# A change to a kernel

A Trainium2 kernel in raw Bass. Each change is traced through the code before it is run; then its result is given, and at the end why.

## The inputs

From the reference program:

~~~python
kernel_name = 'mk_vit_tower_d1_tok_img1024_r4_e19257'
~~~

The reference program's inputs, by name, type and shape:

~~~text
x: float32 [32, 3, 64, 64]
L0_tok_W: float32 [256, 768]
L0_tok_b: float32 [256]
L0_tok_pos_emb: float32 [16, 256]
L0_attn_W_kqv: float32 [256, 768]
L0_attn_b_kqv: float32 [768]
L0_attn_W_proj: float32 [256, 256]
L0_attn_b_proj: float32 [256]
L0_attn_slopes: float32 [16]
L0_ffn_fast_b: float32 [16, 16]
L0_ffn_w_fc: float32 [1024, 256]
L0_ffn_w_proj: float32 [256, 1024]
L0_ffn_u: float32 [1024, 16]
L0_ffn_v: float32 [16, 256]
L0_ffn_gate: float32 []
~~~

## The kernel

This version passes the check below. Parts that the changes do not touch are left out, as marked.

~~~python
from contextlib import ExitStack
import numpy as np
import concourse.bass as bass
from concourse import mybir
F32 = mybir.dt.float32
F32R = mybir.dt.float32r
BF16 = mybir.dt.bfloat16
ALU = mybir.AluOpType
ACT = mybir.ActivationFunctionType
AX = mybir.AxisListType
P = 128
IMAGES, CH, IMG, PATCH = 32, 3, 64, 16
SIDE = IMG // PATCH
S = SIDE * SIDE
TOK = IMAGES * S
FEAT = CH * PATCH * PATCH
E = 256
H, D = 16, 16
HID, RANK = 1024, 16
KF, KE, KH = FEAT // P, E // P, HID // P
HALVES = 2
HT = TOK // HALVES
BH = HT // P
BLOCKS = TOK // P
IPB = P // S
HPG = P // D
GRP = H // HPG
PAIR = 32
PAIRS_H = HT // PAIR
PPB = P // PAIR
IMG_H = HT // S
QUAD = 4
NEG_INF = -1e30
EPS = 1e-5
SCORES = GRP * IMG_H
FOLD = 4 * 2 * RANK
C_ID = 0
C_DUO = C_ID + P
C_QUAD = C_DUO + 2
C_REL = C_QUAD + QUAD
C_NEG = C_REL + S
C_IMG = C_NEG + S
C_SLOPE = C_IMG + 2
C_GATE = C_SLOPE + H
C_QB = C_GATE + 1
C_KB = C_QB + GRP
C_VB = C_KB + GRP
C_END = C_VB + GRP
def build_program(nc, head, pos, tail, consts, w_q, w_k, w_v, w_fc, w_mlp, w_proj, proj_bias, u_t0, v_t0,
                  out_t):
    with ExitStack() as ctx:
        def sb(name, shape, dt=F32):
            return ctx.enter_context(nc.sbuf_tensor(name, shape, dt))
        def sem(name):
            return ctx.enter_context(nc.semaphore(name))
        psum = ctx.enter_context(nc.psum_tensor("psum", [P, 8, 512], F32))
# ... lines 57 to 64 left out
        fc_sb = sb("fc_sb", [P, KH, E])
        mlp_sb = sb("mlp_sb", [P, KE, HID])
# ... lines 67 to 69 left out
        duo_mask = const_sb[:, C_DUO:C_DUO + 2]
# ... lines 71 to 78 left out
        v_bias = const_sb[:, C_VB:C_END]
# ... lines 80 to 92 left out
        mlp_sum = sb("mlp_sum", [P, KE])
        fc_scale = sb("fc_scale", [P, 4, KH])
        mlp_scale = sb("mlp_scale", [P, 3, KE])
        abs_junk = sb("abs_junk", [P, E], BF16)
        fc_tern = sb("fc_tern", [P, KH, E], BF16)
        mlp_tern = sb("mlp_tern", [P, KE, HID], BF16)
        fc_t = sb("fc_t", [P, KE, HID], F32R)
        mlp_t = sb("mlp_t", [P, KH, E], F32R)
        uf_sb = sb("uf_sb", [P, KH, RANK])
        u_scaled = sb("u_scaled", [P, KH, RANK])
        u_fold = sb("u_fold", [P, KH, 2, 2, 2, RANK], F32R)
        u_t = sb("u_t", [FOLD, HID], F32R)
        h1 = sb("h1", [P, BLOCKS, E])
        h2 = h1
        bn6 = sb("bn6", [P, 2, BLOCKS, 6])
        mv = sb("mv", [P, 2, BLOCKS, 2])
# ... lines 109 to 113 left out
        z2t_hi, z2t_lo = zt_hi, zt_lo
# ... lines 115 to 119 left out
        prob = sb("prob", [P, HALVES, SCORES, S])
        prob_n = sb("prob_n", [P, SCORES, 2, S])
        prob_t = sb("prob_t", [P, HALVES, 2, BH, HPG, PAIR])
        smax = sb("smax", [P, HALVES, SCORES])
        ssum = sb("ssum", [P, HALVES, SCORES])
        srec = sb("srec", [P, HALVES, SCORES])
        y_duo = sb("y_duo", [P, 2, GRP * BH, PPB, PAIR])
        yt = sb("yt", [P, HALVES, GRP, HT])
        h2_t = sb("h2_t", [P, HALVES, KE, HT])
        low_t = sb("low_t", [FOLD, HALVES, HT], F32R)
        RING = 3
        relu = head_sb[:, :, :].rearrange("p k t -> p (k t)")[:, 0:RING * 512].rearrange(
            "p (r a t) -> p r a t", r=RING, a=2)
# ... lines 133 to 144 left out
        y_ps = [psum[:, 0:4, 0:HT], psum[:, 4:8, 0:HT]]
        o_ps = [bank[b][:, 0:E] for b in (0, 1, 4, 5)]
        fct_ps = [bank[i][:, :].bitcast(BF16) for i in (6, 3)]
        ut_ps = [bank[4], bank[5]]
        mlpt_ps = [bank[i][:, :].bitcast(BF16) for i in (6, 7)]
        z2t_ps = [bank[2], bank[3]]
        h2t_ps = [bank[6], bank[6]]
        low_ps = [bank[1][:, 0:HT], bank[4][:, 0:HT]]
        FCB = [bank[i] for i in (0, 2, 1, 0, 5, 1, 2, 0)]
# ... lines 154 to 177 left out
        fc_summed_dve = sem("fc_summed_dve")
        fc_scaled = sem("fc_scaled")
        mlp_summed = sem("mlp_summed")
        mlp_scaled = sem("mlp_scaled")
        fc_cmp = sem("fc_cmp")
        fc_cmp_dve = sem("fc_cmp_dve")
        fc_ternary = sem("fc_ternary")
        mlp_cmp = sem("mlp_cmp")
        mlp_ternary = sem("mlp_ternary")
        fct_turned = sem("fct_turned")
        fct_ready = sem("fct_ready")
        mlpt_turned = sem("mlpt_turned")
        mlpt_ready = sem("mlpt_ready")
        uf_done, uf_copied = sem("uf_done"), sem("uf_copied")
        u_step = sem("u_step")
        ut_turned = sem("ut_turned")
        ut_ready = sem("ut_ready")
# ... lines 195 to 211 left out
        k_spread_dve = sem("k_spread_dve")
# ... lines 213 to 223 left out
        duo_ready = sem("duo_ready")
        yt_ready = sem("yt_ready")
# ... lines 226 to 228 left out
        var2 = sem("var2")
        std2 = sem("std2")
        rstd2 = sem("rstd2")
        z2_ready = sem("z2_ready")
        z2t_turned = sem("z2t_turned")
        z2t_hi_ready = sem("z2t_hi_ready")
        z2t_lo_ready = sem("z2t_lo_ready")
        h2t_turned = sem("h2t_turned")
        h2t_ready = sem("h2t_ready")
# ... lines 238 to 247 left out
        out_ready = sem("out_ready")
        block = ctx.enter_context(nc.Block())
        WARM_PRODUCTS = 14
        STEPS = KH // 2
        LAST = KF - 2
        Q, K, V = 0, 1, 2
        FC_DVE = 4
        FC_ACT = 3
        @block.sync
        def _(sp):
            for k in range(KF):
                if k == LAST:
                    sp.dma_start(pos_sb[:, :, :], pos).then_inc(pos_in, 16)
                sp.dma_start(head_sb[:, k, :], head[:, k, :]).then_inc(head_in[k], 16)
            sp.dma_start(tail_sb[:, 0, :, :], tail[:, 0, :, :]).then_inc(tail_in[0], 16)
            sp.dma_start(const_sb[:, :], consts).then_inc(const_in, 16)
            sp.dma_start(tail_sb[:, 1, :, :], tail[:, 1, :, :]).then_inc(tail_in[1], 16)
            sp.dma_start(kqv_sb[:, K, :, :], w_k).then_inc(k_in, 16)
            sp.dma_start(kqv_sb[:, Q, :, :], w_q).then_inc(q_in, 16)
            sp.dma_start(u_sb[:, :], u_t0).then_inc(small_in, 16)
            sp.dma_start(kqv_sb[:, V, :, :], w_v).then_inc(v_in, 16)
            for i in range(2):
                half = slice(i * KH // 2, (i + 1) * KH // 2)
                sp.dma_start(fc_sb[:, half, :], w_fc[:, half, :]).then_inc(fc_in[i], 16)
            sp.dma_start(proj_bias_sb[:, :], proj_bias.broadcast_to([P, E])).then_inc(proj_bias_in, 16)
            for o in range(KE):
                sp.dma_start(mlp_sb[:, o, :], w_mlp[:, o, :]).then_inc(mlp_in[o], 16)
            sp.dma_start(v_sb[:, :, :], v_t0).then_inc(v0_in, 16)
            sp.dma_start(proj_sb[:, :, :], w_proj).then_inc(proj_in, 16)
            for f in range(HALVES):
                for m in range(KE):
                    sp.wait_ge(out_ready, f * KE + m + 1)
                    sp.dma_start(out_t[m * P:(m + 1) * P, f * HT:(f + 1) * HT],
                                 out_sb[:, f, m, :]).then_inc(out_done, 16)
            sp.wait_ge(out_done, 16 * HALVES * KE)
        @block.tensor
        def _(pe):
            def embed(k, b):
                lhs = head_sb[:, k, b * P:(b + 1) * P] if b < BH else tail_sb[:, b - BH, k, :]
                return pe.matmul(tok_ps[b], lhs, head_sb[:, k, HT:HT + E], start=k == 0, stop=k == KF - 1)
            def turn(f, src, dst, ready, signal):
                for b in range(BH):
                    pe.wait_ge(ready, f * BH + b + 1)
                    for k in range(KE):
                        mm = pe.transpose(dst[:, k * HT + b * P:k * HT + (b + 1) * P],
                                          src[:, f * BH + b, k * P:(k + 1) * P], ident)
                mm.then_inc(signal, 1)
# ... lines 295 to 307 left out
            def query(f):
                qkv(f, Q, q_ps, q_w_hi, q_w_lo, q_done)
            def key(f):
                qkv(f, K, k_ps, k_w_hi, k_w_lo, k_done)
# ... lines 312 to 324 left out
            def score_bias(f):
                pe.wait_ge(alibi_step, 4)
                pe.wait_ge(identr_done, 1)
                for r in range(2):
                    for i, part in enumerate((alibi_hi, alibi_lo)):
                        bias = part[:, r * HPG:(r + 1) * HPG, :].rearrange("p (o h) s -> p o (h s)", o=1)
                        pe.matmul(s_ps[f][:, r, :], ident_r[:, :], bias.broadcast_to([P, BH, HPG * S]),
                                  start=i == 0, stop=False, skip_group_check=True)
            def scores(f):
                pe.wait_ge(q_copied, f + 1)
                pe.wait_ge(k_spread_act, f + 1)
                if f == 0:
                    pe.wait_ge(k_spread_dve, 1)
                pe.wait_ge(k_spread_pool, f + 1)
                for b in range(BH):
                    for g in range(GRP):
                        c = (b * GRP + g) * QUAD * S
                        for j in range(PPB):
                            n = b * PPB + j
                            for i in range(2):
                                for r in range(2):
                                    rows = slice(r * 64, (r + 1) * 64)
                                    mm = pe.matmul(
                                        s_ps[f][j * PAIR:(j + 1) * PAIR, r, c:c + QUAD * S],
                                        q_pad[rows, f, g * PAIRS_H + n, 2 * i:2 * i + 2, :],
                                        k_spread[rows, f, g * IMG_H + 2 * n + i, :, :],
                                        start=False, stop=True, skip_group_check=True)
                mm.then_inc(s_done, 1)
            def values(f):
                pe.wait_ge(v_copied, f + 1)
                for b in range(BH):
                    pe.wait_ge(pt_ready, f * BH + b + 1)
                    for g in range(GRP):
                        for i in range(QUAD):
                            r, h = divmod(2 * i, QUAD)
                            c = (g * BH + b) * 2 * PAIR
                            e = g * P + i * PAIR
                            for j in range(PPB):
                                keys = slice(j * PAIR, (j + 1) * PAIR)
                                mm = pe.matmul(y_ps[f][i * PAIR:(i + 1) * PAIR, j, c:c + 2 * PAIR],
                                               v_sb2[keys, f, b, e:e + PAIR],
                                               prob_t[keys, f, r, b, g * QUAD + h:g * QUAD + h + 2, :],
                                               start=True, stop=True)
                mm.then_inc(y_done, 1)
            def project(f):
                pe.wait_ge(proj_in, 16)
                pe.wait_ge(yt_ready, f + 1)
                for b in range(BH):
                    for g in range(GRP):
                        mm = pe.matmul(o_ps[f * BH + b], yt[:, f, g, b * P:(b + 1) * P], proj_sb[:, g, :],
                                       start=g == 0, stop=g == GRP - 1)
                    mm.then_inc(o_done, 1)
            def fold_u():
                pe.wait_ge(small_in, 16)
                for m in range(KH):
                    mm = pe.matmul(uf_ps[:, m * RANK:(m + 1) * RANK], u_sb[:, m * P:(m + 1) * P], u_sb[:, HID:HID + RANK],
                                   start=True, stop=True)
                mm.then_inc(uf_done, 1)
            def turn_u():
                pe.wait_ge(u_step, 6)
                for i in range(2):
                    for m in range(4):
                        mm = pe.transpose(ut_ps[i][:, m * P:(m + 1) * P],
                                          u_fold[:, 4 * i + m, :, :, :, :].bitcast(F32), ident)
                    mm.then_inc(ut_turned, 1)
            def turn_fc(i):
                pe.wait_ge(identbf_done, 1)
                pe.wait_ge(fc_ternary, KH // 2 * (i + 1))
                for k in range(KE):
                    for m in range(4):
                        c = (k * 4 + m) * P
                        mm = pe.transpose(fct_ps[i][:, c:c + P], fc_tern[:, 4 * i + m, k * P:(k + 1) * P],
                                          ident_bf[:, :])
                mm.then_inc(fct_turned, 1)
            def turn_mlp():
                pe.wait_ge(mlp_ternary, KE)
                for i in range(2):
                    for m in range(4):
                        for o in range(KE):
                            c = (m * KE + o) * P
                            mm = pe.transpose(mlpt_ps[i][:, c:c + P],
                                              mlp_tern[:, o, (4 * i + m) * P:(4 * i + m + 1) * P], ident_bf[:, :])
                    mm.then_inc(mlpt_turned, 1)
            def low_rank(f):
                pe.wait_ge(fold_step, 3)
                pe.wait_ge(z2t_hi_ready, f + 1)
                pe.wait_ge(z2t_lo_ready, f + 1)
                for k in range(KE):
                    for i, part in enumerate((z2t_hi, z2t_lo)):
                        mm = pe.matmul(low_ps[f], v_fold[:, k, :, :, :], part[f][:, k, :],
                                       start=k == 0 and i == 0, stop=k == KE - 1 and i == 1)
                mm.then_inc(low_done, 1)
            def hidden_main(f, j):
                n = f * STEPS + j
                pe.wait_ge(fct_ready, j // 2 + 1)
                for a in range(2):
                    m = 2 * j + a
                    for k in range(KE):
                        for i, part in enumerate((z2t_hi, z2t_lo)):
                            pe.matmul(FCB[n][:, a * HT:(a + 1) * HT], fc_t[:, k, m * P:(m + 1) * P],
                                      part[f][:, k, :], start=a == 0 and k == 0 and i == 0, stop=False,
                                      skip_group_check=True)
            def hidden_low(f, j):
                pe.wait_ge(ut_ready, 2)
                pe.wait_ge(low_ready, f + 1)
                n = f * STEPS + j
                for a in range(2):
                    m = 2 * j + a
                    mm = pe.matmul(FCB[n][:, a * HT:(a + 1) * HT], u_t[:, m * P:(m + 1) * P],
                                   low_t[:, f, :], start=False, stop=True, skip_group_check=True)
                mm.then_inc(fc_done, 1)
            def hidden(f, j):
                hidden_main(f, j)
                hidden_low(f, j)
            def mlp_out(f, j):
                n = f * STEPS + j
                pe.wait_ge(sq_hi_ready, n + 1)
                if f == 0:
                    pe.wait_ge(sq_lo_pool, j + 1)
                else:
                    pe.wait_ge(sq_lo_ready, j + 1)
                last = j == STEPS - 1
                order = [(a, m) for m in range(KE) for a in range(2)] if last else \
                    [(a, m) for a in range(2) for m in range(KE)]
                for a, m in order:
                    w = mlp_t[:, 2 * j + a, m * P:(m + 1) * P]
                    for i, part in enumerate((sq_hi, sq_lo)):
                        mm = pe.matmul(mlp_ps[f][m], w, part[:, n % RING, a, :],
                                       start=j == 0 and a == 0 and i == 0 and (m == 0 or f == 1),
                                       stop=last and a == 1 and i == 1, skip_group_check=True)
                    if last and a == 1 and m == 0:
                        mm.then_inc(mlp_tile, 1)
                mm.then_inc(mlp_step, 1)
# ... lines 458 to 499 left out
            pe.wait_ge(q_copied, 2)
            pe.wait_ge(v_copied, 1)
            values(0)
            pe.wait_ge(v_copied, 2)
            turn_fc(0)
            pe.wait_ge(shift_ready, 2)
            project(0)
            turn_u()
            pe.wait_ge(fct_ready, 1)
            pe.wait_ge(ut_ready, 2)
            pe.wait_ge(k_copied, 2)
            values(1)
            turn(0, z, z2t_ps[0], z2_ready, z2t_turned)
            turn_fc(1)
            low_rank(0)
            hidden_main(0, 0)
            hidden_main(0, 1)
            hidden_low(0, 0)
            hidden_low(0, 1)
            project(1)
            hidden(0, 2)
            turn_mlp()
            pe.wait_ge(relu_ready, 2)
            hidden(0, 3)
            pe.wait_ge(mlpt_ready, 1)
            turn(0, h2, h2t_ps[0], h2_ready, h2t_turned)
            pe.wait_ge(mlpt_ready, 2)
            mlp_out(0, 0)
            turn(1, z, z2t_ps[1], z2_ready, z2t_turned)
            mlp_out(0, 1)
            low_rank(1)
            pe.wait_ge(h2t_ready, 1)
            turn(1, h2, h2t_ps[1], h2_ready, h2t_turned)
            hidden(1, 0)
            mlp_out(0, 2)
            pe.wait_ge(relu_ready, 6)
            hidden(1, 1)
            mlp_out(0, 3)
            pe.wait_ge(h2t_ready, 2)
            hidden(1, 2)
            mlp_out(1, 0)
            pe.wait_ge(relu_ready, 8)
            hidden(1, 3)
            mlp_out(1, 1)
            mlp_out(1, 2)
            mlp_out(1, 3)
        @block.scalar
        def _(act):
            act.wait_ge(eps_set, 1)
            nc.scalar.activation(table_junk[:, :], eps_sb[:, :], ACT.Sqrt)
            def norm_std(b, which, var_ready, std_ready):
                act.wait_ge(var_ready, b + 1)
                nc.scalar.activation(std[:, which, b:b + 1], mv[:, which, b, 1:2], ACT.Sqrt,
                                     bias=eps_sb[:, 0:1]).then_inc(std_ready, 1)
            def weight_high(which, arrived, ready):
                act.wait_ge(arrived, 16)
                nc.scalar.activation(kqv_hi[:, which, :, :], kqv_sb[:, which, :, :], ACT.Copy).then_inc(ready, 1)
            def copy_out(dst, src, turned, count, ready):
                act.wait_ge(turned, count)
                nc.scalar.activation(dst, src, ACT.Copy).then_inc(ready, 1)
            def fc_sums(tiles):
                for m in tiles:
                    act.wait_ge(fc_in[m // (KH // 2)], 16)
                    if m > 0:
                        act.wait_ge(fc_summed, m)
                    nc.scalar.activation(abs_junk[:, :], fc_sb[:, m, :], ACT.Abs,
                                         accum_out=fc_sum[:, m:m + 1]).then_inc(fc_summed, 1)
            def mlp_sums(o):
                act.wait_ge(mlp_in[o], 16)
                if o > 0:
                    act.wait_ge(mlp_summed, o)
                nc.scalar.activation(mlp_tern[:, 0, :], mlp_sb[:, o, :], ACT.Abs,
                                     accum_out=mlp_sum[:, o:o + 1]).then_inc(mlp_summed, 1)
            def query_copy(f):
                act.wait_ge(const_in, 16)
                act.wait_ge(q_zero, 1)
                act.wait_ge(q_done, f + 1)
                for g in range(GRP):
                    src = q_ps[f][:, g * HT:(g + 1) * HT].rearrange("p (n i s) -> p n i s", i=2, s=S)
                    last = nc.scalar.activation(q_pad[:, f, g * PAIRS_H:(g + 1) * PAIRS_H, 0:4:3, :], src,
                                                ACT.Identity, bias=q_bias[:, g:g + 1])
                last.then_inc(q_copied, 1)
            def key_copy(f):
                act.wait_ge(k_done, f + 1)
                for g in range(GRP):
                    last = nc.scalar.activation(k_sb[:, f, g, :], k_ps[f][:, g * HT:(g + 1) * HT],
                                                ACT.Identity, bias=k_bias[:, g:g + 1])
                last.then_inc(k_copied, 1)
            def key_spread(f, heads):
                act.wait_ge(k_copied, f + 1)
                src = k_sb[:, f, :, :].rearrange("p g (n s) -> p (g n) s", s=S)
                for h in heads:
                    last = nc.scalar.activation(k_spread[:, f, :, h, :], src, ACT.Copy, scale=quad_mask[:, h:h + 1])
                last.then_inc(k_spread_act, 1)
            def exponentials(f):
                act.wait_ge(shift_ready, f + 1)
                nc.scalar.activation(prob[:, f, :, :], shifted[:, f, :, :], ACT.Exp,
                                     scale=float(D) ** -0.5).then_inc(prob_ready, 1)
            def value_copy(f):
                act.wait_ge(v_done, f + 1)
                nc.scalar.activation(v_sb2[:, f, :, :], v_ps[f].rearrange("p (b e) -> p b e", b=BH),
                                     ACT.Copy).then_inc(v_copied, 1)
            def duo_rows(f):
                act.wait_ge(y_done, f + 1)
                if f > 0:
                    act.wait_ge(yt_ready, f)
                src = y_ps[f].rearrange("p j (c h q) -> p j c h q", h=2, q=PAIR)
                for h in range(2):
                    nc.scalar.activation(y_duo[:, h, :, :, :].rearrange("p c j q -> p j c q"),
                                         src[:, :, :, h, :], ACT.Copy,
                                         scale=duo_mask[:, h:h + 1]).then_inc(duo_ready, 1)
            norm_std(0, 0, var1, std1)
            norm_std(1, 0, var1, std1)
            weight_high(K, k_in, k_w_hi)
            weight_high(Q, q_in, q_w_hi)
            copy_out(zt_hi[0][:, :, :], zt_ps[0][:, :], zt_turned, 1, zt_hi_ready)
            norm_std(2, 0, var1, std1)
            weight_high(V, v_in, v_w_hi)
            copy_out(uf_sb[:, :, :], uf_ps.rearrange("p (m r) -> p m r", r=RANK), uf_done, 1, uf_copied)
            fc_sums(range(0, FC_ACT))
            key_spread(0, (0,))
            query_copy(0)
            norm_std(3, 0, var1, std1)
            nc.scalar.activation(table_junk[:, :], eps_sb[:, :], ACT.Exp)
            copy_out(zt_hi[1][:, :, :], zt_ps[1][:, :], zt_turned, 2, zt_hi_ready)
            exponentials(0)
            value_copy(0)
            key_copy(1)
            key_spread(1, (0, 1))
            query_copy(1)
            mlp_sums(0)
            value_copy(1)
            mlp_sums(1)
            exponentials(1)
            duo_rows(0)
            fct = [fct_ps[i].rearrange("p (k c) -> p k c", k=KE) for i in range(2)]
            copy_out(fc_t[:, :, 0:512], fct[0], fct_turned, 1, fct_ready)
            nc.scalar.activation(table_junk[:, :], eps_sb[:, :], ACT.Sqrt)
            norm_std(0, 1, var2, std2)
            norm_std(1, 1, var2, std2)
            for i in range(2):
                copy_out(u_t[:, i * 512:(i + 1) * 512], ut_ps[i], ut_turned, i + 1, ut_ready)
            duo_rows(1)
            copy_out(z2t_hi[0][:, :, :], z2t_ps[0][:, :], z2t_turned, 1, z2t_hi_ready)
            copy_out(fc_t[:, :, 512:1024], fct[1], fct_turned, 2, fct_ready)
            def low_high(f):
                act.wait_ge(low_done, f + 1)
                nc.scalar.activation(low_t[:, f, :], low_ps[f], ACT.Copy).then_inc(low_hi_ready, 1)
            def squares(n):
                f, j = divmod(n, STEPS)
                free = n - RING
                if free >= STEPS:
                    act.wait_ge(sq_ready, free - STEPS + 1)
                elif free >= 0:
                    act.wait_ge(sq_pool, free + 1)
                act.wait_ge(fc_done, n + 1)
                for a in range(2):
                    m = 2 * j + a
                    nc.scalar.activation(relu[:, n % RING, a, :], FCB[n][:, a * HT:(a + 1) * HT],
                                         ACT.Relu, scale=fc_scale[:, 0, m:m + 1]).then_inc(relu_ready, 1)
                if n >= RING:
                    act.wait_ge(mlp_step, n - RING + 1)
                act.wait_ge(relu_ready, 2 * n + 2)
                nc.scalar.activation(sq_hi[:, n % RING, :, :], relu[:, n % RING, :, :],
                                     ACT.Square).then_inc(sq_hi_ready, 1)
            low_high(0)
            squares(0)
            squares(1)
            for i in range(2):
                copy_out(mlp_t[:, 4 * i:4 * i + 4, :], mlpt_ps[i], mlpt_turned, i + 1, mlpt_ready)
            norm_std(2, 1, var2, std2)
            norm_std(3, 1, var2, std2)
            squares(2)
            copy_out(h2_t[:, 0, :, :], h2t_ps[0][:, :], h2t_turned, 1, h2t_ready)
            squares(3)
            copy_out(z2t_hi[1][:, :, :], z2t_ps[1][:, :], z2t_turned, 2, z2t_hi_ready)
            low_high(1)
            copy_out(h2_t[:, 1, :, :], h2t_ps[1][:, :], h2t_turned, 2, h2t_ready)
            for n in range(STEPS, HALVES * STEPS):
                squares(n)
        @block.vector
        def _(dve):
            dve.memset(warm[:, :], 0.0).then_inc(warm_set, 1)
            dve.memset(eps_sb[:, :], EPS).then_inc(eps_set, 1)
            def fc_sums(tiles):
                dve.wait_ge(fc_in[1], 16)
                dve.tensor_reduce(fc_sum[:, tiles], fc_sb[:, tiles, :], AX.X, ALU.add,
                                  apply_absolute_value=True).then_inc(fc_summed_dve, 1)
            def scales(sums, scale, n, length, summed, scaled):
                dve.wait_ge(summed, n)
                dve.tensor_scalar(scale[:, 0, :], sums[:, :], 1.0 / length, EPS, ALU.mult,
                                  ALU.max).then_inc(scaled, 1)
                dve.wait_ge(scaled, 1)
                dve.tensor_scalar(scale[:, 1, :], scale[:, 0, :], 0.5, None, ALU.mult).then_inc(scaled, 1)
                dve.tensor_scalar(scale[:, 2, :], scale[:, 0, :], -0.5, None, ALU.mult).then_inc(scaled, 1)
            def fc_below(tiles):
                dve.wait_ge(fc_scaled, 3)
                for m in tiles:
                    dve.tensor_scalar(fc_tern[:, m, :], fc_sb[:, m, :], fc_scale[:, 2, m:m + 1], None,
                                      ALU.is_lt).then_inc(fc_cmp_dve, 1)
            def ternary(w, scale, tern, m, cmp, count, ready):
                dve.wait_ge(cmp, count)
                dve.scalar_tensor_tensor(tern[:, m, :], w[:, m, :], scale[:, 1, m:m + 1], tern[:, m, :],
                                         ALU.is_gt, ALU.subtract).then_inc(ready, 1)
            def fc_ternaries(tiles):
                for m in tiles:
                    if m < FC_DVE:
                        ternary(fc_sb, fc_scale, fc_tern, m, fc_cmp_dve, m + 1, fc_ternary)
                    else:
                        ternary(fc_sb, fc_scale, fc_tern, m, fc_cmp, m - FC_DVE + 1, fc_ternary)
# ... lines 710 to 716 left out
            def normalise(b, which, hidden_state, std_sem, rstd_sem, z_sem):
                dve.wait_ge(std_sem, b + 1)
                dve.reciprocal(rstd[:, which, b:b + 1], std[:, which, b:b + 1]).then_inc(rstd_sem, 1)
                dve.wait_ge(rstd_sem, b + 1)
                dve.tensor_scalar(z[:, b, :], hidden_state[:, b, :], mv[:, which, b, 0:1], rstd[:, which, b:b + 1],
                                  ALU.subtract, ALU.mult).then_inc(z_sem, 1)
            def stats1(b):
                stats(b, 0, h1, tok_ps[b], posb, tok_done, h1_ready, bn1, var1)
            def normalise1(b):
                normalise(b, 0, h1, std1, rstd1, z1_ready)
            def stats2(b):
                dve.wait_ge(residual_ready, b // BH + 1)
                stats(b, 1, h2, o_ps[b], h1[:, b, :], o_done, h2_ready, bn2, var2)
            def normalise2(b):
                normalise(b, 1, h2, std2, rstd2, z2_ready)
            def low_part(dst, src, hi, count, hi_ready, signal):
                dve.wait_ge(hi_ready, count)
                dve.tensor_tensor(dst, src, hi.bitcast(F32), ALU.subtract).then_inc(signal, 1)
            def zt_low(f):
                low_part(zt_lo[f][:, :, :], zt_ps[f][:, :].rearrange("p (k t) -> p k t", k=KE), zt_hi[f][:, :, :],
                         f + 1, zt_hi_ready, zt_lo_ready)
            def z2t_low(f):
                low_part(z2t_lo[f][:, :, :], z2t_ps[f][:, :].rearrange("p (k t) -> p k t", k=KE),
                         z2t_hi[f][:, :, :], f + 1, z2t_hi_ready, z2t_lo_ready)
            def key_copy(f):
                dve.wait_ge(k_done, f + 1)
                dve.tensor_tensor(k_sb[:, f, :, :], k_ps[f].rearrange("p (g t) -> p g t", g=GRP),
                                  k_bias.rearrange("p (g o) -> p g o", o=1).broadcast_to([P, GRP, HT]),
                                  ALU.add).then_inc(k_copied, 1)
            def key_spread(f, heads):
                dve.wait_ge(k_copied, f + 1)
                src = k_sb[:, f, :, :].rearrange("p g (n s) -> p (g n) s", s=S)
                for h in heads:
                    last = dve.tensor_scalar(k_spread[:, f, :, h, :], src, quad_mask[:, h:h + 1], None, ALU.mult)
                last.then_inc(k_spread_dve, 1)
            def per_row(t, f):
                return t[:, f, :].rearrange("p (n o) -> p n o", o=1).broadcast_to([P, SCORES, S])
            def softmax_shift(f):
                dve.wait_ge(s_done, f + 1)
                rows_ = s_ps[f].rearrange("p r (n s) -> p r n s", s=S)
                max_ = smax[:, f, :].rearrange("p (r n o) -> p r n o", r=2, o=1)
                dve.tensor_reduce(max_[:, :, :, 0], rows_, AX.X, ALU.max).then_inc(max_ready, 1)
                dve.wait_ge(max_ready, f + 1)
                dve.tensor_tensor(shifted[:, f, :, :].rearrange("p (r n) s -> p r n s", r=2), rows_,
                                  max_.broadcast_to([P, 2, SCORES // 2, S]), ALU.subtract).then_inc(shift_ready, 1)
            def softmax_sum(f):
                dve.wait_ge(prob_ready, f + 1)
                dve.tensor_reduce(ssum[:, f, :], prob[:, f, :, :], AX.X, ALU.add).then_inc(sum_ready, 1)
                dve.wait_ge(sum_ready, f + 1)
                dve.reciprocal(srec[:, f, :], ssum[:, f, :]).then_inc(recip_ready, 1)
            def softmax_divide(f):
                dve.wait_ge(recip_ready, f + 1)
                if f > 0:
                    dve.wait_ge(pt_ready, BH * f)
                for i in range(2):
                    dve.scalar_tensor_tensor(prob_n[:, :, i, :], prob[:, f, :, :], img_mask[:, i:i + 1],
                                             per_row(srec, f), ALU.mult, ALU.mult).then_inc(norm_ready, 1)
                dve.wait_ge(norm_ready, 2 * f + 2)
                src = prob_n[:, :, :, :].rearrange("p (r b h) i s -> p r b h (i s)", r=2, b=BH)
                for b in range(BH):
                    dve.transpose(prob_t[:, f, :, b, :, :], src[:, :, b, :, :]).then_inc(pt_ready, 1)
            def rows_sum(f):
                dve.wait_ge(duo_ready, 2 * f + 2)
                for g in range(GRP):
                    even, odd = (y_duo[:, h, g * BH:(g + 1) * BH, :, :].rearrange("p c j q -> p (c j q)")
                                 for h in range(2))
                    last = dve.scalar_tensor_tensor(yt[:, f, g, :], even, v_bias[:, g:g + 1], odd, ALU.add, ALU.add)
                last.then_inc(yt_ready, 1)
            def low_rank_factors():
                dve.wait_ge(uf_copied, 1)
                dve.wait_ge(fc_scaled, 1)
                dve.reciprocal(fc_scale[:, 3, :], fc_scale[:, 0, :]).then_inc(u_step, 1)
                dve.wait_ge(u_step, 1)
                recip = fc_scale[:, 3, :].rearrange("p (m o) -> p m o", o=1).broadcast_to([P, KH, RANK])
                dve.scalar_tensor_tensor(u_scaled[:, :, :], uf_sb[:, :, :], gate, recip,
                                         ALU.mult, ALU.mult).then_inc(u_step, 1)
            def low_low(f):
                dve.wait_ge(low_hi_ready, f + 1)
                rows = slice(FOLD // 2, FOLD)
                dve.tensor_tensor(low_t[rows, f, :], low_ps[f][rows, :], low_t[rows, f, :].bitcast(F32),
                                  ALU.subtract).then_inc(low_ready, 1)
            def result(f, m):
                if f == 1 and m == 0:
# ... lines 800 to 805 left out
            def square(n):
                r = n % RING
                dve.wait_ge(relu_ready, 2 * n + 2)
                if n - RING < STEPS:
                    dve.wait_ge(sq_lo_pool, n - RING + 1)
                dve.tensor_tensor(sq[:, r, :, :], relu[:, r, :, :], relu[:, r, :, :], ALU.mult).then_inc(sq_ready, 1)
            def square_low(n):
                r = n % RING
                dve.wait_ge(mlp_step, n - RING + 1)
                dve.wait_ge(sq_ready, n - STEPS + 1)
                low_part(sq_lo[:, r, :, :], sq[:, r, :, :], sq_hi[:, r, :, :], n + 1, sq_hi_ready, sq_lo_ready)
            dve.wait_ge(posb_done, 1)
# ... lines 818 to 825 left out
            key_spread(0, (2, 3))
            fc_sums(slice(FC_ACT, KH))
            stats1(3)
            dve.wait_ge(fc_summed_dve, 1)
            scales(fc_sum, fc_scale, FC_ACT, E, fc_summed, fc_scaled)
            normalise1(3)
            softmax_shift(0)
            zt_low(1)
            softmax_sum(0)
            softmax_divide(0)
            fc_below(range(0, FC_DVE))
            fc_ternaries(range(0, 4))
            low_rank_factors()
            softmax_shift(1)
            scales(mlp_sum, mlp_scale, KE, HID, mlp_summed, mlp_scaled)
            softmax_sum(1)
            softmax_divide(1)
            rows_sum(0)
            fc_ternaries(range(4, KH))
            stats2(0)
            stats2(1)
            normalise2(0)
            normalise2(1)
            z2t_low(0)
            rows_sum(1)
            low_low(0)
            ternary(mlp_sb, mlp_scale, mlp_tern, 0, mlp_cmp, 1, mlp_ternary)
            ternary(mlp_sb, mlp_scale, mlp_tern, 1, mlp_cmp, 2, mlp_ternary)
            stats2(2)
            stats2(3)
            normalise2(2)
            normalise2(3)
            z2t_low(1)
            low_low(1)
            for n in range(STEPS, HALVES * STEPS):
                square(n)
                square_low(n)
                if n == HALVES * STEPS - 2:
                    result(0, 0)
# ... lines 865 to 868 left out
        def _(pool):
            pool.memset(q_pad[:, :, :, :, :], 0.0).then_inc(q_zero, 1)
            pool.wait_ge(pos_in, 16)
            pool.tensor_tensor(posb, pos_sb[:, 0, :], pos_sb[:, 1, :], ALU.add).then_inc(posb_done, 1)
            def bias_tables():
                pool.wait_ge(const_in, 16)
# ... lines 875 to 888 left out
            def weight_low(which, hi_ready, signal):
                pool.wait_ge(hi_ready, 1)
                pool.tensor_tensor(kqv_lo[:, which, :, :], kqv_sb[:, which, :, :],
                                   kqv_hi[:, which, :, :].bitcast(F32), ALU.subtract).then_inc(signal, 1)
# ... lines 893 to 896 left out
            def residual(f):
                pool.wait_ge(proj_bias_in, 16)
                pool.wait_ge(z1_ready, BH * (f + 1))
                rows_ = h1[:, f * BH:(f + 1) * BH, :]
                pool.tensor_tensor(rows_, rows_, proj_bias_sb[:, :].rearrange("p (o e) -> p o e", o=1).broadcast_to(
                    [P, BH, E]), ALU.add).then_inc(residual_ready, 1)
            def key_spread(f, heads):
                pool.wait_ge(k_copied, f + 1)
                src = k_sb[:, f, :, :].rearrange("p g (n s) -> p (g n) s", s=S)
                for h in heads:
                    last = pool.tensor_scalar(k_spread[:, f, :, h, :], src, quad_mask[:, h:h + 1], 1.0,
                                              ALU.mult, ALU.mult)
                last.then_inc(k_spread_pool, 1)
            def square(n):
                r = n % RING
                pool.wait_ge(relu_ready, 2 * n + 2)
                if n >= RING:
                    pool.wait_ge(sq_lo_pool, n - RING + 1)
                pool.tensor_tensor(sq[:, r, :, :], relu[:, r, :, :], relu[:, r, :, :],
                                   ALU.mult).then_inc(sq_pool, 1)
                pool.wait_ge(sq_pool, n + 1)
                pool.wait_ge(sq_hi_ready, n + 1)
                if n >= RING:
                    pool.wait_ge(mlp_step, n - RING + 1)
                pool.tensor_tensor(sq_lo[:, r, :, :], sq[:, r, :, :], sq_hi[:, r, :, :].bitcast(F32),
                                   ALU.subtract).then_inc(sq_lo_pool, 1)
            def below(w, scale, dst, tiles, scaled, signal):
                pool.wait_ge(scaled, 3)
                for m in tiles:
                    pool.tensor_scalar(dst[:, m, :], w[:, m, :], scale[:, 2, m:m + 1], None,
                                       ALU.is_lt).then_inc(signal, 1)
            def value_factors():
                pool.wait_ge(v0_in, 16)
                hi, lo = v_fold[:, :, 0, 0, :], v_fold[:, :, 0, 1, :]
                pool.tensor_scalar(hi, v_sb[:, :, :], 1.0, 1.0, ALU.mult, ALU.mult).then_inc(fold_step, 1)
                pool.wait_ge(fold_step, 1)
                pool.tensor_tensor(lo, v_sb[:, :, :], hi.bitcast(F32), ALU.subtract).then_inc(fold_step, 1)
                pool.wait_ge(fold_step, 2)
                for i in range(1, 4):
                    last = pool.tensor_scalar(v_fold[:, :, i, :, :], v_fold[:, :, 0, :, :].bitcast(F32), 1.0, 1.0,
                                              ALU.mult, ALU.mult)
                last.then_inc(fold_step, 1)
            def hidden_factors():
                hi, lo = u_fold[:, :, 0, 0, 0, :], u_fold[:, :, 0, 1, 0, :]
                pool.wait_ge(u_step, 2)
                pool.tensor_scalar(hi, u_scaled[:, :, :], 1.0, 1.0, ALU.mult, ALU.mult).then_inc(u_step, 1)
                pool.wait_ge(u_step, 3)
                pool.tensor_tensor(lo, u_scaled[:, :, :], hi.bitcast(F32), ALU.subtract).then_inc(u_step, 1)
                pool.wait_ge(u_step, 4)
                pool.tensor_scalar(u_fold[:, :, 0, :, 1, :], u_fold[:, :, 0, :, 0, :].bitcast(F32), 1.0, 1.0,
                                   ALU.mult, ALU.mult).then_inc(u_step, 1)
                pool.wait_ge(u_step, 5)
                pool.tensor_scalar(u_fold[:, :, 1, :, :, :].rearrange("p m a b r -> p m (a b r)"),
                                   u_fold[:, :, 0, :, :, :].rearrange("p m a b r -> p m (a b r)").bitcast(F32),
                                   1.0, 1.0, ALU.mult, ALU.mult).then_inc(u_step, 1)
            key_spread(0, (1,))
            weight_low(V, v_w_hi, v_w_lo)
            residual(0)
            below(fc_sb, fc_scale, fc_tern, range(FC_DVE, KH), fc_scaled, fc_cmp)
            key_spread(1, (2, 3))
            residual(1)
            hidden_factors()
            below(mlp_sb, mlp_scale, mlp_tern, range(KE), mlp_scaled, mlp_cmp)
            value_factors()
            for n in range(STEPS):
                square(n)
def shape_constants():
    p = np.arange(P)
    key, query = np.arange(S)[None, :], (p % S)[:, None]
    seen = key <= query
    c = np.zeros((P, C_END), np.float32)
    c[:, C_ID:C_ID + P] = np.eye(P)
    c[:, C_DUO:C_DUO + 2] = p[:, None] // D % 2 == np.arange(2)[None, :]
    c[:, C_QUAD:C_QUAD + QUAD] = p[:, None] // D % QUAD == np.arange(QUAD)[None, :]
    c[:, C_IMG:C_IMG + 2] = p[:, None] // S % 2 == np.arange(2)[None, :]
    c[:, C_REL:C_REL + S] = D ** 0.5 * np.where(seen, key - query, 0)
    c[:, C_NEG:C_NEG + S] = np.where(seen, 0.0, D ** 0.5 * NEG_INF)
    return c
def kernel(x, L0_tok_W, L0_tok_b, L0_tok_pos_emb, L0_attn_W_kqv, L0_attn_b_kqv, L0_attn_W_proj,
# ... lines 976 to 980 left out
    def by_partition(w):
        return w.reshape(-1, P, w.shape[-1]).transpose(1, 0, 2)
# ... lines 983 to 992 left out
    arrays = {
        "head": np.concatenate([x_t[:, :, 0:HT], by_partition(a(L0_tok_W).T)], axis=2),
        "pos": np.stack([np.tile(a(L0_tok_pos_emb), (IPB, 1)), np.tile(a(L0_tok_b), (P, 1))], axis=1),
# ... lines 996 to 1007 left out
    args = {n: nc.dram_tensor(n, t.shape, mybir.dt.from_np(t.dtype), kind="ExternalInput").ap()
            for n, t in arrays.items()}
    out_t = nc.dram_tensor("out_t", (E, TOK), F32, kind="ExternalOutput").ap()
# ... lines 1011 to 1014 left out
~~~

## The check

Each version is built for the chip and then run in the instruction-level simulator with its race detector on. The run must end, and the outputs must be finite and agree with the reference within bounds. A version can fail by a data race, a semaphore race, a deadlock, NaN or inf, wrong values, a read of memory that it has not written, or a refusal by the build. The simulator fills memory that was never written with NaN and refuses most reads of bytes that still belong to an earlier tile.

## Change 1, to the kernel above

~~~diff
--- before.py
+++ after.py
@@ -99,6 +99,7 @@
         fc_t = sb("fc_t", [P, KE, HID], F32R)
         mlp_t = sb("mlp_t", [P, KH, E], F32R)
         uf_sb = sb("uf_sb", [P, KH, RANK])
+        fc_above = sb("fc_above", [P, E], BF16)
         u_scaled = sb("u_scaled", [P, KH, RANK])
         u_fold = sb("u_fold", [P, KH, 2, 2, 2, RANK], F32R)
         u_t = sb("u_t", [FOLD, HID], F32R)
@@ -123,7 +124,7 @@
         smax = sb("smax", [P, HALVES, SCORES])
         ssum = sb("ssum", [P, HALVES, SCORES])
         srec = sb("srec", [P, HALVES, SCORES])
-        y_duo = sb("y_duo", [P, 2, GRP * BH, PPB, PAIR])
+        y_duo = sb("y_duo", [P, 2, GRP, BH, PPB, PAIR])
         yt = sb("yt", [P, HALVES, GRP, HT])
         h2_t = sb("h2_t", [P, HALVES, KE, HT])
         low_t = sb("low_t", [FOLD, HALVES, HT], F32R)
@@ -181,7 +182,8 @@
         mlp_scaled = sem("mlp_scaled")
         fc_cmp = sem("fc_cmp")
         fc_cmp_dve = sem("fc_cmp_dve")
-        fc_ternary = sem("fc_ternary")
+        fc_ternary, fc_ternary_pool = sem("fc_ternary"), sem("fc_ternary_pool")
+        above_step = sem("above_step")
         mlp_cmp = sem("mlp_cmp")
         mlp_ternary = sem("mlp_ternary")
         fct_turned = sem("fct_turned")
@@ -251,7 +253,7 @@
         STEPS = KH // 2
         LAST = KF - 2
         Q, K, V = 0, 1, 2
-        FC_DVE = 4
+        FC_DVE, FC_POOL = 4, 6
         FC_ACT = 3
         @block.sync
         def _(sp):
@@ -333,8 +335,7 @@
             def scores(f):
                 pe.wait_ge(q_copied, f + 1)
                 pe.wait_ge(k_spread_act, f + 1)
-                if f == 0:
-                    pe.wait_ge(k_spread_dve, 1)
+                pe.wait_ge(k_spread_dve, f + 1)
                 pe.wait_ge(k_spread_pool, f + 1)
                 for b in range(BH):
                     for g in range(GRP):
@@ -389,7 +390,9 @@
                     mm.then_inc(ut_turned, 1)
             def turn_fc(i):
                 pe.wait_ge(identbf_done, 1)
-                pe.wait_ge(fc_ternary, KH // 2 * (i + 1))
+                pe.wait_ge(fc_ternary, (FC_DVE, FC_POOL)[i])
+                if i == 1:
+                    pe.wait_ge(fc_ternary_pool, KH - FC_POOL)
                 for k in range(KE):
                     for m in range(4):
                         c = (k * 4 + m) * P
@@ -503,43 +506,45 @@
             pe.wait_ge(v_copied, 2)
             turn_fc(0)
             pe.wait_ge(shift_ready, 2)
+            turn_u()
+            pe.wait_ge(duo_ready, 3)
+            turn_fc(1)
             project(0)
-            turn_u()
             pe.wait_ge(fct_ready, 1)
             pe.wait_ge(ut_ready, 2)
             pe.wait_ge(k_copied, 2)
             values(1)
             turn(0, z, z2t_ps[0], z2_ready, z2t_turned)
-            turn_fc(1)
+            project(1)
             low_rank(0)
             hidden_main(0, 0)
             hidden_main(0, 1)
             hidden_low(0, 0)
             hidden_low(0, 1)
-            project(1)
             hidden(0, 2)
-            turn_mlp()
+            pe.wait_ge(fct_ready, 2)
+            turn(1, z, z2t_ps[1], z2_ready, z2t_turned)
             pe.wait_ge(relu_ready, 2)
             hidden(0, 3)
+            turn_mlp()
             pe.wait_ge(mlpt_ready, 1)
             turn(0, h2, h2t_ps[0], h2_ready, h2t_turned)
+            low_rank(1)
             pe.wait_ge(mlpt_ready, 2)
             mlp_out(0, 0)
-            turn(1, z, z2t_ps[1], z2_ready, z2t_turned)
+            hidden(1, 0)
             mlp_out(0, 1)
-            low_rank(1)
             pe.wait_ge(h2t_ready, 1)
             turn(1, h2, h2t_ps[1], h2_ready, h2t_turned)
-            hidden(1, 0)
-            mlp_out(0, 2)
             pe.wait_ge(relu_ready, 6)
             hidden(1, 1)
+            mlp_out(0, 2)
+            hidden(1, 2)
             mlp_out(0, 3)
-            pe.wait_ge(h2t_ready, 2)
-            hidden(1, 2)
-            mlp_out(1, 0)
             pe.wait_ge(relu_ready, 8)
             hidden(1, 3)
+            pe.wait_ge(h2t_ready, 2)
+            mlp_out(1, 0)
             mlp_out(1, 1)
             mlp_out(1, 2)
             mlp_out(1, 3)
@@ -603,11 +608,14 @@
                 act.wait_ge(y_done, f + 1)
                 if f > 0:
                     act.wait_ge(yt_ready, f)
+                src = y_ps[f].rearrange("p j (g b h q) -> p g j b h q", g=GRP, h=2, q=PAIR)
+                dst = y_duo[:, :, :, :, :, :].rearrange("p h g b j q -> p h g j b q")
+                for g in range(GRP):
+                    nc.scalar.activation(dst[:, 0, g], src[:, g, :, :, 0, :], ACT.Identity, scale=duo_mask[:, 0:1],
+                                         bias=v_bias[:, g:g + 1]).then_inc(duo_ready, 1)
                 src = y_ps[f].rearrange("p j (c h q) -> p j c h q", h=2, q=PAIR)
-                for h in range(2):
-                    nc.scalar.activation(y_duo[:, h, :, :, :].rearrange("p c j q -> p j c q"),
-                                         src[:, :, :, h, :], ACT.Copy,
-                                         scale=duo_mask[:, h:h + 1]).then_inc(duo_ready, 1)
+                dst = y_duo[:, 1, :, :, :, :].rearrange("p g b j q -> p j (g b) q")
+                nc.scalar.activation(dst, src[:, :, :, 1, :], ACT.Copy, scale=duo_mask[:, 1:2]).then_inc(duo_ready, 1)
             norm_std(0, 0, var1, std1)
             norm_std(1, 0, var1, std1)
             weight_high(K, k_in, k_w_hi)
@@ -619,29 +627,29 @@
             fc_sums(range(0, FC_ACT))
             key_spread(0, (0,))
             query_copy(0)
+            mlp_sums(0)
             norm_std(3, 0, var1, std1)
             nc.scalar.activation(table_junk[:, :], eps_sb[:, :], ACT.Exp)
             copy_out(zt_hi[1][:, :, :], zt_ps[1][:, :], zt_turned, 2, zt_hi_ready)
             exponentials(0)
             value_copy(0)
+            mlp_sums(1)
             key_copy(1)
             key_spread(1, (0, 1))
             query_copy(1)
-            mlp_sums(0)
             value_copy(1)
-            mlp_sums(1)
             exponentials(1)
             duo_rows(0)
             fct = [fct_ps[i].rearrange("p (k c) -> p k c", k=KE) for i in range(2)]
             copy_out(fc_t[:, :, 0:512], fct[0], fct_turned, 1, fct_ready)
+            for i in range(2):
+                copy_out(u_t[:, i * 512:(i + 1) * 512], ut_ps[i], ut_turned, i + 1, ut_ready)
+            copy_out(fc_t[:, :, 512:1024], fct[1], fct_turned, 2, fct_ready)
             nc.scalar.activation(table_junk[:, :], eps_sb[:, :], ACT.Sqrt)
             norm_std(0, 1, var2, std2)
             norm_std(1, 1, var2, std2)
-            for i in range(2):
-                copy_out(u_t[:, i * 512:(i + 1) * 512], ut_ps[i], ut_turned, i + 1, ut_ready)
             duo_rows(1)
             copy_out(z2t_hi[0][:, :, :], z2t_ps[0][:, :], z2t_turned, 1, z2t_hi_ready)
-            copy_out(fc_t[:, :, 512:1024], fct[1], fct_turned, 2, fct_ready)
             def low_high(f):
                 act.wait_ge(low_done, f + 1)
                 nc.scalar.activation(low_t[:, f, :], low_ps[f], ACT.Copy).then_inc(low_hi_ready, 1)
@@ -664,18 +672,19 @@
                                      ACT.Square).then_inc(sq_hi_ready, 1)
             low_high(0)
             squares(0)
+            norm_std(2, 1, var2, std2)
+            norm_std(3, 1, var2, std2)
             squares(1)
+            copy_out(z2t_hi[1][:, :, :], z2t_ps[1][:, :], z2t_turned, 2, z2t_hi_ready)
+            squares(2)
             for i in range(2):
                 copy_out(mlp_t[:, 4 * i:4 * i + 4, :], mlpt_ps[i], mlpt_turned, i + 1, mlpt_ready)
-            norm_std(2, 1, var2, std2)
-            norm_std(3, 1, var2, std2)
-            squares(2)
+            low_high(1)
+            squares(3)
             copy_out(h2_t[:, 0, :, :], h2t_ps[0][:, :], h2t_turned, 1, h2t_ready)
-            squares(3)
-            copy_out(z2t_hi[1][:, :, :], z2t_ps[1][:, :], z2t_turned, 2, z2t_hi_ready)
-            low_high(1)
+            squares(4)
             copy_out(h2_t[:, 1, :, :], h2t_ps[1][:, :], h2t_turned, 2, h2t_ready)
-            for n in range(STEPS, HALVES * STEPS):
+            for n in range(STEPS + 1, HALVES * STEPS):
                 squares(n)
         @block.vector
         def _(dve):
@@ -775,13 +784,6 @@
                 src = prob_n[:, :, :, :].rearrange("p (r b h) i s -> p r b h (i s)", r=2, b=BH)
                 for b in range(BH):
                     dve.transpose(prob_t[:, f, :, b, :, :], src[:, :, b, :, :]).then_inc(pt_ready, 1)
-            def rows_sum(f):
-                dve.wait_ge(duo_ready, 2 * f + 2)
-                for g in range(GRP):
-                    even, odd = (y_duo[:, h, g * BH:(g + 1) * BH, :, :].rearrange("p c j q -> p (c j q)")
-                                 for h in range(2))
-                    last = dve.scalar_tensor_tensor(yt[:, f, g, :], even, v_bias[:, g:g + 1], odd, ALU.add, ALU.add)
-                last.then_inc(yt_ready, 1)
             def low_rank_factors():
                 dve.wait_ge(uf_copied, 1)
                 dve.wait_ge(fc_scaled, 1)
@@ -829,32 +831,31 @@
             dve.wait_ge(fc_summed_dve, 1)
             scales(fc_sum, fc_scale, FC_ACT, E, fc_summed, fc_scaled)
             normalise1(3)
+            low_rank_factors()
             softmax_shift(0)
             zt_low(1)
             softmax_sum(0)
             softmax_divide(0)
+            scales(mlp_sum, mlp_scale, KE, HID, mlp_summed, mlp_scaled)
+            key_spread(1, (3,))
             fc_below(range(0, FC_DVE))
             fc_ternaries(range(0, 4))
-            low_rank_factors()
             softmax_shift(1)
-            scales(mlp_sum, mlp_scale, KE, HID, mlp_summed, mlp_scaled)
+            fc_ternaries(range(4, FC_POOL))
             softmax_sum(1)
             softmax_divide(1)
-            rows_sum(0)
-            fc_ternaries(range(4, KH))
             stats2(0)
             stats2(1)
             normalise2(0)
             normalise2(1)
+            ternary(mlp_sb, mlp_scale, mlp_tern, 0, mlp_cmp, 1, mlp_ternary)
             z2t_low(0)
-            rows_sum(1)
-            low_low(0)
-            ternary(mlp_sb, mlp_scale, mlp_tern, 0, mlp_cmp, 1, mlp_ternary)
-            ternary(mlp_sb, mlp_scale, mlp_tern, 1, mlp_cmp, 2, mlp_ternary)
             stats2(2)
             stats2(3)
+            low_low(0)
             normalise2(2)
             normalise2(3)
+            ternary(mlp_sb, mlp_scale, mlp_tern, 1, mlp_cmp, 2, mlp_ternary)
             z2t_low(1)
             low_low(1)
             for n in range(STEPS, HALVES * STEPS):
@@ -936,6 +937,20 @@
                     last = pool.tensor_scalar(v_fold[:, :, i, :, :], v_fold[:, :, 0, :, :].bitcast(F32), 1.0, 1.0,
                                               ALU.mult, ALU.mult)
                 last.then_inc(fold_step, 1)
+            def rows_sum(f):
+                pool.wait_ge(duo_ready, 3 * f + 3)
+                even, odd = (y_duo[:, h, :, :, :, :].rearrange("p g b j q -> p (g b j q)") for h in range(2))
+                pool.tensor_tensor(yt[:, f, :, :].rearrange("p g t -> p (g t)"), even, odd,
+                                   ALU.add).then_inc(yt_ready, 1)
+            def fc_ternaries(tiles):
+                for m in tiles:
+                    pool.tensor_scalar(fc_above[:, :], fc_sb[:, m, :], fc_scale[:, 1, m:m + 1], None,
+                                       ALU.is_gt).then_inc(above_step, 1)
+                    pool.wait_ge(above_step, m - FC_POOL + 1)
+                    pool.wait_ge(fc_cmp, m - FC_DVE + 1)
+                    pool.tensor_tensor(fc_tern[:, m, :], fc_above[:, :], fc_tern[:, m, :],
+                                       ALU.subtract).then_inc(fc_ternary_pool, 1)
+                    pool.wait_ge(fc_ternary_pool, m - FC_POOL + 1)
             def hidden_factors():
                 hi, lo = u_fold[:, :, 0, 0, 0, :], u_fold[:, :, 0, 1, 0, :]
                 pool.wait_ge(u_step, 2)
@@ -951,13 +966,17 @@
                                    1.0, 1.0, ALU.mult, ALU.mult).then_inc(u_step, 1)
             key_spread(0, (1,))
             weight_low(V, v_w_hi, v_w_lo)
+            below(fc_sb, fc_scale, fc_tern, range(FC_DVE, KH), fc_scaled, fc_cmp)
+            hidden_factors()
+            key_spread(1, (2,))
+            fc_ternaries(range(FC_POOL, KH))
+            below(mlp_sb, mlp_scale, mlp_tern, range(1), mlp_scaled, mlp_cmp)
             residual(0)
-            below(fc_sb, fc_scale, fc_tern, range(FC_DVE, KH), fc_scaled, fc_cmp)
-            key_spread(1, (2, 3))
+            rows_sum(0)
+            below(mlp_sb, mlp_scale, mlp_tern, range(1, 2), mlp_scaled, mlp_cmp)
+            value_factors()
             residual(1)
-            hidden_factors()
-            below(mlp_sb, mlp_scale, mlp_tern, range(KE), mlp_scaled, mlp_cmp)
-            value_factors()
+            rows_sum(1)
             for n in range(STEPS):
                 square(n)
 def shape_constants():
~~~

### Trace

1. The diff, hunk by hunk.
 - `fc_above` [P, 256] BF16 is new, 512 bytes per partition.
 - `y_duo` becomes [P, 2, 2, 2, 4, 32], with the same bytes.
 - Semaphores `fc_ternary_pool` and `above_step` are new; `FC_POOL` = 6.
 - `scores` waits `k_spread_dve` f + 1.
 - `turn_fc` splits its wait.
 - The PE order changes: `turn_u` and `turn_fc(1)` before `project(0)`, `project(1)` before `low_rank(0)`, `turn(1, z, ...)` and `low_rank(1)` earlier, `turn_mlp` later, the second half's hidden products earlier.
 - `duo_rows` makes three increments and adds `v_bias`.
 - The ACT order changes: `mlp_sums`, the `u_t` and `fc_t` copies, `norm_std`, `squares`.
 - `rows_sum` leaves DVE for Pool.
 - The DVE order changes, with head 3 of `key_spread(1)` now on DVE.
 - Pool gains `rows_sum` and `fc_ternaries`, in a new order.

2. Ternary tiles. DVE does m = 0..5 and Pool 6, 7. `turn_fc(0)` waits `fc_ternary` 4; `turn_fc(1)` waits 6 and `fc_ternary_pool` 8 - 6 = 2. For tiles 4 and 5 DVE waits `fc_cmp` 1 and 2. Pool at m = 6 writes `fc_above`, waits `above_step` 1 and `fc_cmp` 3, subtracts, then waits `fc_ternary_pool` 1; at m = 7 the values are 2, 4, 2. Can m = 7 overwrite `fc_above` while the subtract still reads it? The last wait excludes it. Scale row 1 is covered for Pool by `pool.wait_ge(scaled, 3)` in `below`. The value is above minus below, as before. The operands are SBUF only, legal for Pool. Nothing is left open here.

3. Key spread for f = 1: ACT heads (0, 1), Pool 2, DVE 3, so all four are written. `k_spread_dve` rises to 1 and then 2 from DVE alone. PE waits for 2, which replaces the unwritten-head danger.

4. `duo_rows` shapes. `y_ps[f]` is [P, 4, 256] and 256 = g2 · b2 · h2 · q32; `values` writes at `c = (g * BH + b) * 2 * PAIR`, which matches (g b h q). `src[:, g, :, :, 0, :]` is [P, 4, 2, 32], and `dst[:, 0, g]` is (j, b, q) = [P, 4, 2, 32]. The odd pass has (j, c, q) on both sides, with (g b) contiguous. The sum is mask0·y + bias + mask1·y, where the old code added the bias in `rows_sum`. `v_bias` comes from `const_sb`, for which ACT waits in `query_copy`. The Trainium skill's ScalarE page states that ACTIVATE computes func(scale·in + bias) with per-partition pointers for both. The result is legal and equal.

5. `rows_sum` on Pool. It waits `duo_ready` 3 for f = 0 and 6 for f = 1, all from ACT. (g b j q) is 512 elements, equal to `yt[:, f]` as (g t), with t = (b j q). Can `duo_rows(1)` overwrite `y_duo` too early? `act.wait_ge(yt_ready, f)` with f = 1 waits for Pool's completed read. `project(f)` waits `yt_ready` f + 1. Ordered both ways.

6. PSUM reuse on the new PE path, in the first half.
 - `turn_u` fills banks 4, 5 after `shift_ready` 2. That implies both score reads ended, and `scores(1)` had waited for the key spreads and `q_copied` 2; `v_copied` 2 was also met. Earlier DVE reads, `zt_low(1)` and `stats1(3)`, precede `softmax_shift(1)` on DVE's FIFO.
 - `turn_fc(1)` fills bank 3, part of `y_ps[0]`. Could ACT still read that bank? `pe.wait_ge(duo_ready, 3)` is met only by the third and last activation of half 0.
 - `project(0)` writes banks 0, 1 after `yt_ready` 1.
 - `values(1)` takes 4 to 7 after `fct_ready` 1 and `ut_ready` 2.
 - `project(1)` uses 4, 5 after `yt_ready` 2, so after `duo_ready` 6.

7. PSUM, later.
 - `low_rank(0)` in bank 1 comes after `z2t_lo_ready` 1, behind `stats2(1)`; `hidden(0, 2)` reuses bank 1 after `low_ready` 1.
 - `turn(1, z, ...)` writes bank 3 after `fct_ready` 2.
 - `hidden(0, 3)` writes bank 0 after `relu_ready` 2.
 - `turn_mlp` writes 6, 7 after half 1 of `y_ps` was read; `h2t_ps[0]` in bank 6 waits `mlpt_ready` 1.
 - `low_rank(1)` in bank 4 follows `z2_ready` 4, behind `stats2(2)`; `hidden(1, 0)` in bank 5 follows the read of `o_ps[3]`.
 - `hidden(1, 1)` and `hidden(1, 2)` use banks 1 and 2 after `relu_ready` 6, covering steps 1 and 2. `hidden(1, 3)` in bank 0 waits `relu_ready` 8.
 - The definition of `mlp_ps` is left out. `h2t_ready` 2 still precedes `mlp_out(1, 0)`, which now follows `hidden(1, 3)`.

8. Is there a cycle, in the middle? DVE's `scales(mlp...)` waits `mlp_summed` 2, from ACT after `value_copy(0)`; ACT has by then needed only `shift_ready` 1, earlier on DVE. DVE's `key_spread(1, (3,))` needs ACT's `key_copy(1)`, which follows `mlp_sums(1)`. Pool's `hidden_factors` needs `u_step` 2, now early on DVE; its `key_spread(1, (2,))` needs the same `key_copy(1)`. Then `softmax_shift(1)`, `exponentials(1)` and `duo_rows(0)` proceed. ACT's second `fc_t` copy needs `turn_fc(1)`, whose inputs all come earlier: `duo_ready` 3, DVE tiles 4, 5 and Pool tiles 6, 7. `norm_std(0, 1)` needs `project(0)`, which needs Pool's `rows_sum(0)`, behind `mlp_scaled` 3 already made. The qkv lines left out only feed this part.

9. A cycle at the end? `low_low(0)` needs `low_rank(0)`, behind `project(1)` and Pool's `value_factors`; `stats2(2)` and `stats2(3)` need `project(1)` too. ACT's `squares(0)` needs `low_ready` 1; then `norm_std(2, 1)` and `norm_std(3, 1)` release `normalise2`, so `turn(1, z, ...)` gets `z2_ready` 4. `mlp_ternary` 2 follows `normalise2(3)` without waiting on `turn_mlp`. `low_high(1)` sits before `squares(3)`, so `hidden(1, 0)` gets `low_ready` 2 while `squares(3)` awaits `mlp_step` 1 from `mlp_out(0, 0)`, already issued ahead. `squares(4)` needs `mlp_step` 2 from `mlp_out(0, 1)`, before PE's `h2t_ready` 1 wait. `squares(5)` needs `fc_done` 6 and `mlp_step` 3; `mlp_out(0, 2)` follows `hidden(1, 1)`. `squares(6)` needs `mlp_step` 4, and `mlp_out(0, 3)` needs only `sq_hi_ready` 4. `squares(7)` needs `mlp_step` 5: `mlp_out(1, 0)` needs `sq_hi_ready` 5 and `sq_lo_ready` 1 from DVE. `h2t_ready` 2 comes right after `squares(4)`. Every edge points backwards, so the chain drains.

10. Remaining SBUF order. `mlp_sums` uses `mlp_tern[:, 0, :]` as junk earlier; Pool's `below` on it waits `mlp_scaled` 3, after both sums. Pool's two `below` calls raise `mlp_cmp` to 1 and 2, as DVE expects. `residual(0)` moves later, and `stats2` waits `residual_ready`. `low_rank_factors` moves earlier but waits `uf_copied` and `fc_scaled` itself. The relu ring's waits are unchanged; the views on left-out lines cannot be checked, but the squares do not start earlier relative to the attention part.

11. Weighing. No fault was found on any path. The riskiest new access is `turn_fc(1)` writing bank 3 under half 0's attention output, closed by `pe.wait_ge(duo_ready, 3)`. Next is the longer ACT wait chain, which resolves in issue order. What remains uncertain lies in left-out views. The forecast is a pass.

Verdict before the run: it passes the check (chance of passing: 86 in 100).

### Result

The version passed the check.

## Why change 1 passed

A near version deadlocked:

~~~text
DeadlockException: Deadlock detected!
simulate(): machine quiescent with 53 timeline(s) still parked — deadlock:
  core 0 I-1158: parked on SemWait { wait: SyncWait { sync_type: semaphore, id: 190, ant_name: Some("std2"), wait_mode: sem_ge_imm, wait_value: Some(3), wait_reg: None }, receive_overhead_ns: 7 }
  core 0 I-1276: parked on SemWait { wait: SyncWait { sync_type: semaphore, id: 202, ant_name: Some("relu_ready"), wait_mode: sem_ge_imm, wait_value: Some(6), wait_reg: None }, receive_overhead_ns: 35 }
[cut]
~~~

From that version to this one (the hunks that bear on the fault; 16 others are left out):

~~~diff
--- before.py
+++ after.py
@@ -664,16 +673,17 @@
             low_high(0)
             squares(0)
+            norm_std(2, 1, var2, std2)
+            norm_std(3, 1, var2, std2)
             squares(1)
+            copy_out(z2t_hi[1][:, :, :], z2t_ps[1][:, :], z2t_turned, 2, z2t_hi_ready)
+            squares(2)
             for i in range(2):
                 copy_out(mlp_t[:, 4 * i:4 * i + 4, :], mlpt_ps[i], mlpt_turned, i + 1, mlpt_ready)
-            norm_std(2, 1, var2, std2)
-            norm_std(3, 1, var2, std2)
-            squares(2)
+            low_high(1)
+            squares(3)
             copy_out(h2_t[:, 0, :, :], h2t_ps[0][:, :], h2t_turned, 1, h2t_ready)
-            squares(3)
-            copy_out(z2t_hi[1][:, :, :], z2t_ps[1][:, :], z2t_turned, 2, z2t_hi_ready)
-            low_high(1)
+            squares(4)
             copy_out(h2_t[:, 1, :, :], h2t_ps[1][:, :], h2t_turned, 2, h2t_ready)
-            for n in range(STEPS, HALVES * STEPS):
+            for n in range(STEPS + 1, HALVES * STEPS):
                 squares(n)
         @block.vector
@@ -846,12 +849,9 @@
             normalise2(0)
             normalise2(1)
-            fc_ternaries(range(4, 6))
+            ternary(mlp_sb, mlp_scale, mlp_tern, 0, mlp_cmp, 1, mlp_ternary)
             z2t_low(0)
-            rows_sum(1)
-            fc_ternaries(range(6, 8))
-            low_low(0)
             stats2(2)
             stats2(3)
-            ternary(mlp_sb, mlp_scale, mlp_tern, 0, mlp_cmp, 1, mlp_ternary)
+            low_low(0)
             normalise2(2)
             normalise2(3)
~~~

The rule comes from the code: each engine meets its waits in issue order, so a wait placed ahead of the instruction that would release it closes a cycle.

The easiest break is DVE's `ternary(mlp_sb, mlp_scale, mlp_tern, 1, ...)` sitting behind `normalise2(2)` and `normalise2(3)`. PE's `turn_mlp` waits `mlp_ternary` 2, so it needs that instruction. `normalise2(2)` needs `std2` 3 from ACT.

In the near version ACT issued `squares(1)`, then the two `mlp_t` copies, and only then `norm_std(2, 1, var2, std2)`. The copies wait for `mlpt_turned`, raised by `turn_mlp`. That closes DVE, ACT, PE, DVE. The message's `std2` wait of 3 is likely DVE in `normalise2(2)`. Its `relu_ready` wait of 6 is likely Pool's `square(2)`, since `squares(0)` and `squares(1)` give 4. PE's own wait of 6 lies beyond `turn_mlp`. The waits for `mlp_ternary` and `mlpt_turned` are not in the printed part of the message.

This version issues both `norm_std` lines before `squares(1)`, so `std2` 3 and 4 never depend on `turn_mlp`. The kernel before the change also had the copies before `norm_std(2, 1)`, but DVE made both MLP ternaries before `stats2(2)`, which protected it.

On a chip. No chip run of this version is shown, and a pass in the simulator leaves that open.

The trace in hindsight. Step 9 decided it: `norm_std(2, 1)` and `norm_std(3, 1)` release `normalise2`, and `mlp_ternary` 2 comes without `turn_mlp`. It did not name the `mlp_t` copies as the edge avoided, and step 11 ranked bank 3 as riskiest.

Step 8, "needed only `shift_ready` 1": by then ACT had also waited for `var1` 4, `zt_turned` 2 and `v_done` 1, among others.

Step 9, "`mlp_out(0, 3)` needs only `sq_hi_ready` 4": it also waits for `sq_lo_pool` 4. Neither slip changes the result.

Step 7 left `mlp_ps` open, step 8 rested on the left-out qkv lines, and step 10 left views unchecked. The pass settles these for the simulator only.

To carry over. When per-engine orders are shuffled, follow each cross-engine wait to its releasing instruction and list everything issued ahead of that on its own engine; here, the `mlp_t` copies against `norm_std(2, 1)` and the second MLP ternary.
